# A change to a kernel

A Trainium2 kernel in raw Bass. Each change is traced through the code before it is run; then its result is given, and at the end why.

## The inputs

From the reference program:

~~~python
kernel_name = 'mk_gnn_resnorm_d2_gnn_r8_756aa2'
~~~

The reference program's inputs, by name, type and shape:

~~~text
x: float32 [12500, 256]
src: int32 [212500]
dst: int32 [212500]
edge_attr_4: float32 [212500, 4]
edge_attr_8: float32 [212500, 8]
node_vec1: float32 [12500, 1]
L0_gnn_sc_w0: float32 [64, 64]
L0_gnn_sc_w1: float32 [64, 64]
L0_gnn_lin1_w0: float32 [64, 64]
L0_gnn_lin1_w1: float32 [64, 64]
L0_gnn_fc_w1: float32 [8, 64]
L0_gnn_fc_w2: float32 [64, 256]
L0_gnn_lin2_w00: float32 [64, 64]
L0_gnn_lin2_w01: float32 [64, 64]
L0_gnn_lin2_w10: float32 [64, 64]
L0_gnn_lin2_w11: float32 [64, 64]
L1_gnn_lin_w: float32 [256, 256]
L1_gnn_att: float32 [8, 64]
L1_gnn_ln_w: float32 [256]
L1_gnn_ln_b: float32 [256]
~~~

## The kernel

This version passes the check below. Parts that the changes do not touch are left out, as marked.

~~~python
import math
from contextlib import ExitStack
import concourse.bass as bass
from concourse import mybir
from concourse.alu_op_type import AluOpType as ALU
F32 = mybir.dt.float32
I32 = mybir.dt.int32
ACT = mybir.ActivationFunctionType
AX = mybir.AxisListType.X
P = 128
NODES = 12500
EDGES = 212500
FEAT = 256
MUL = 64
SCALARS = 8
HEADS = 8
HEAD_DIM = FEAT // HEADS
BATCH = 7
BATCHES = 2 * math.ceil(NODES / P / BATCH / 2)
NODE_TILES = BATCHES * BATCH
NODES_PAD = NODE_TILES * P
TILES = 14
HALF = TILES // 2
GROUP = TILES * P
GROUPS = 2 * math.ceil(EDGES / GROUP / 2)
EDGES_PAD = GROUPS * GROUP
PER_ROW = EDGES_PAD // P
WINDOW = 128
# ... lines 29 to 32 left out
AHEAD = 3
HIDDEN_AT, COPY_AT, ADD_AT = 7, 1, 4
NEG = -1e30
# ... lines 36 to 38 left out
NEG_SLOPE = 0.2
# ... lines 40 to 43 left out
def in_pairs(eng, steps, body, peeled=1):
    for i in range(peeled):
        body(i, i == 0, False)
# ... lines 47 to 52 stand in the diff
class Phase:
    def __init__(self, nc, name):
# ... lines 55 to 62 left out
    def sb(self, name, shape, dt=F32):
        return self.stack.enter_context(self.nc.sbuf_tensor(f"{self.name}_{name}", shape, dt))
    def ps(self, name, shape, dt=F32):
        return self.stack.enter_context(self.nc.psum_tensor(f"{self.name}_{name}", shape, dt))
    def sem(self, name):
        s = self.stack.enter_context(self.nc.semaphore(f"{self.name}_{name}"))
        self.sems.append(s)
        return s
# ... lines 71 to 81 left out
            def _(sp):
                sp.dma_start(c["factor"][:], io["node_factor"]).then_inc(loaded, 16)
                with nc.allow_non_contiguous_dma(reason="one destination of each group"):
                    per_group = io["dst"].rearrange("(o g e) -> o g e", o=1, e=GROUP)
                    sp.dma_start(c["first_dst"][:], per_group[:, :, 0]).then_inc(loaded, 16)
                    sp.dma_start(c["last_dst"][:], per_group[:, :, GROUP - 1]).then_inc(loaded, 16)
                sp.wait_ge(loaded, 48)
            @block.gpsimd
            def _(pool):
                nc.gpsimd.iota(c["ramp"][:], [[1, WINDOW]], base=0, channel_multiplier=0,
                               allow_small_or_imprecise_dtypes=True).then_inc(ramped, 1)
                nc.gpsimd.memset(ones[:], 1.0).then_inc(zeroed, 1)
                pool.wait_ge(zeroed, 1)
                nc.gpsimd.affine_select(out=c["ident"][:], in_=ones[:], compare_op=ALU.is_equal, fill=0.0,
                                        base=0, pattern=[[-1, P]], channel_multiplier=1).then_inc(ramped, 1)
                pool.wait_ge(ramped, 2)
# ... lines 98 to 107 left out
                nc.vector.tensor_copy(c["span"][:], c["span_f"][:]).then_inc(made, 1)
                nc.vector.tensor_scalar(c["factor8"][:], c["factor"][:], 1.0 / math.sqrt(MUL), None,
                                        ALU.mult).then_inc(made, 1)
def batch_rows(table, s):
    return table[bass.ds(s * BATCH * P, BATCH * P), :].rearrange("(p j) f -> p (j f)", p=P)
# ... lines 113 to 151 left out
            def _(dve):
                nc.vector.memset(w[:], 0.0).then_inc(zeroed, 1)
                nc.vector.memset(zeros[:], 0.0).then_inc(zeroed, 1)
# ... lines 155 to 195 left out
    span = nc.values_load(c["span"][0:1, 0:1], min_val=0, max_val=NODES_PAD)
# ... lines 197 to 206 left out
    clamped, moved, spread, copied = ph.sem("clamped"), ph.sem("moved"), ph.sem("spread"), ph.sem("copied")
# ... lines 208 to 220 left out
            def _(pe):
                pe.wait_ge(clamped, 1)
                nc.tensor.matmul(bcast[:, 0:GROUPS], c["one_row"][:], c["start_f"][:],
                                 start=True, stop=True).then_inc(spread, 1)
# ... lines 225 to 230 left out
            def _(dve):
                nc.vector.tensor_copy(c["shift"][:], c["first_dst"][:]).then_inc(done, 1)
def convolve_edges(nc, io, c, y, sums):
    with Phase(nc, "conv") as ph:
# ... lines 235 to 237 left out
        ids = ph.sb("ids", [P, 2, 2 * TILES], I32)
        ea = ph.sb("ea", [P, 2, TILES * 4])
        ht = ph.sb("ht", [P, 2, HALF, P])
        xg = ph.sb("xg", [P, 2, TILES, FEAT])
        rel = ph.sb("rel", [P, TILES])
        sel = ph.sb("sel", [P, 2, TILES, WINDOW])
        dots = ph.sb("dots", [P, HALF, 3, MUL])
        dot = ph.sb("dot", [P, 2, HALF, MUL])
        raw = ph.sb("raw", [P, HALF, 5, MUL])
        mids = ph.sb("mids", [P, HALF, 8, MUL])
        agg_s = ph.sb("agg_s", [P, 2, 8 * MUL])
        psum_h = [ph.ps(f"h{b}", [P, 512]) for b in range(2)]
        psum_w = [ph.ps(f"w{n}", [P, 8, MUL]) for n in range(BANKS)]
        psum_a = [ph.ps(f"a{b}", [P, 512]) for b in range(2)]
# ... lines 252 to 265 left out
            def _(sp):
                sp.wait_ge(zeroed, 3)
                for h in range(2):
                    sp.dma_start(fc1[h * SCALARS:(h + 1) * SCALARS, h * MUL:(h + 1) * MUL], io["fc_w1"])\
                        .then_inc(weights_in, 16)
                    sp.dma_start(fc2[h * MUL:(h + 1) * MUL, h], io["fc_w2"]).then_inc(weights_in, 16)
                sp.wait_ge(weights_in, 16 * 4)
        with Phase(nc, "conv_r") as rs:
# ... lines 274 to 277 left out
            rel_done, sel_done, dots_done, dot_part = (rs.sem(n) for n in ("rel", "sel", "dots", "dot_part"))
            dot_done, c_done, raw_done = rs.sem("dot_done"), rs.sem("c_done"), rs.sem("raw_done")
            ad_done, mids_done, agg_done = rs.sem("ad_done"), rs.sem("mids_done"), rs.sem("agg_done")
            copied, added = rs.sem("agg_copied"), rs.sem("added")
            def one_round():
                place()
                with nc.Block() as block:
                    @block.sync
                    def _(sp):
                        def pair(i, first, last):
                            for b in range(2):
# ... lines 289 to 295 left out
                                sp.dma_start(ea[:, b], io["edge_attr"][bass.ds(g, 1)]
                                             .rearrange("o p k -> (o p) k")).then_inc(meta_in[b], 16)
                                sp.dma_start(es[0:2 * SCALARS, b],
                                             io["edge_scalars_t"][:, bass.ds(g * HALF * P, HALF * P)])\
                                    .then_inc(meta_in[b], 16)
# ... lines 301 to 309 stand in the diff
                        def pair(i, first, last):
                            for b in range(2):
                                g = 2 * i + b
                                wait_alone(pool, meta_in[b], 48 * (i + 1))
                                for k in range(TILES):
                                    if not first:
                                        wait_alone(pool, mids_done, TILES * (g - 2) + k + 1)
                                    nc.gpsimd.indirect_dma_start(
                                        xg[:, b, k], None, y,
# ... lines 319 to 330 stand in the diff
                    @block.tensor
# ... lines 332 to 376 left out
                    def _(act):
# ... lines 378 to 387 left out
                        def copy_out(g, b, first):
                            act.wait_ge(agg_done, TILES * (g + 1))
                            if not first:
                                act.wait_ge(added, 16 * (g - 1))
                            nc.scalar.activation(agg_s[:, b], psum_a[b][:], ACT.Copy).then_inc(copied, 1)
                        def pair(i, first, last):
                            if first:
                                silu(0, 0, True)
                            for b in range(2):
                                g = 2 * i + b
                                for k in range(TILES):
# ... lines 399 to 412 stand in the diff
                            if half == 0:
                                dve.wait_ge(meta_in[b], 48 * (i + 1))
# ... lines 415 to 441 left out
                        def pair(i, first, last):
# ... lines 443 to 446 left out
                            for b in range(2):
                                g = 2 * i + b
                                last_g = last and b == 1
                                for k in range(TILES):
# ... lines 451 to 474 left out
                                    if k == 11 and not last_g:
                                        dot_products(g + 1, 1 - b, i + b, 0)
# ... lines 477 to 483 stand in the diff
        w_self = ph.sb("w_self", [P, 2, P])
# ... lines 485 to 498 left out
        std = ph.sb("std", [P, 2, BATCH])
# ... lines 500 to 506 stand in the diff
        psum_t = [ph.ps(f"t{b}", [P, 512]) for b in range(2)]
        psum_p = [ph.ps(f"p{b}", [P, 512]) for b in range(2)]
        zeroed, w_in, w_made, att_out = ph.sem("zeroed"), ph.sem("w_in"), ph.sem("w_made"), ph.sem("att_out")
        x_in = [ph.sem(f"x_in{b}") for b in range(2)]
        stored = [ph.sem(f"stored{b}") for b in range(2)]
# ... lines 512 to 557 left out
            def _(pe):
                pe.wait_ge(w_in, 16 * (14 + 2 * HEADS))
                for r in range(2):
                    for h in range(2):
                        last = nc.tensor.matmul(psum_z[r][:, 0:2 * HEADS], w_proj_t[:, h, r * P:(r + 1) * P],
                                                w_att[:, h], start=(h == 0), stop=(h == 1))
                    last.then_inc(att_done, 1)
# ... lines 565 to 570 left out
        with nc.Block() as block:
            @block.sync
            def _(sp):
                def load(s, b):
                    sp.dma_start(rows[:, b].rearrange("p j q f -> p (j q f)"), batch_rows(sums, s))\
                        .then_inc(x_in[b], 16)
                    sp.dma_start(xt[:, b].rearrange("p c j n -> p c (j n)"),
                                 xt_dram[:, :, bass.ds(s * BATCH * P, BATCH * P)]).then_inc(x_in[b], 16)
# ... lines 579 to 585 stand in the diff
                def pair(i, first, last):
# ... lines 587 to 615 left out
                                mm = nc.tensor.transpose(psum_s[n % 2][:, q], rows[:, b, j, q], c["ident"][:])
# ... lines 617 to 656 left out
            def _(act):
                def pair(i, first, last):
                    def step(t, n, exists):
# ... lines 660 to 676 left out
                        if exists(TURN + 1):
                            b, j = place_of(n - TURN - 1)
                            r = (n - TURN - 1) % 2
# ... lines 680 to 686 stand in the diff
                in_pairs(act, BATCHES, pair, 2)
# ... lines 688 to 726 left out
def source_maxima(nc, io, c, att, scores):
    with Phase(nc, "maxima") as ph:
        src = ph.sb("src", [P, PER_ROW], I32)
        dst = ph.sb("dst", [P, PER_ROW], I32)
        near = ph.sb("near", [P, PER_ROW], I32)
        starts = ph.sb("starts", [P, PER_ROW])
        ends = ph.sb("ends", [P, PER_ROW])
        own = ph.sb("own", [P, HEADS, PER_ROW])
        best = ph.sb("best", [P, HEADS, PER_ROW])
# ... lines 736 to 738 left out
        broken = ph.sb("broken", [P, 1])
        broken8 = ph.sb("broken8", [P, HEADS])
        tail_t = ph.sb("tail_t", [HEADS, P])
        broken_t = ph.sb("broken_t", [HEADS, P])
        chain = ph.sb("chain", [HEADS, P])
        carry_t = ph.sb("carry_t", [HEADS, P])
        carry = ph.sb("carry", [P, HEADS])
# ... lines 746 to 752 left out
        rows_in = [[ph.sem(f"rows_in{b}_{k}") for k in range(TILES)] for b in range(2)]
        idx_done, unpacked, vec, turned = ph.sem("idx_done"), ph.sem("unpacked"), ph.sem("vec"), ph.sem("turned")
# ... lines 755 to 759 left out
        with nc.Block() as block:
# ... lines 761 to 856 left out
            def _(pe):
                for n in range(2):
                    pe.wait_ge(carried, 2 * n + 1)
                    nc.tensor.transpose(psum_t[0:HEADS, 0:P], tail[:], c["ident"][:])
                    nc.tensor.transpose(psum_b[0:HEADS, 0:P], broken8[:], c["ident"][:]).then_inc(turned, 1)
# ... lines 862 to 868 stand in the diff
        ai = ph.sb("ai", [WINDOW, 2, HEADS])
        xg = ph.sb("xg", [P, 2, TILES, FEAT + HEADS])
        agg_s = ph.sb("agg_s", [P, 2, FEAT + HEADS])
        rel = ph.sb("rel", [P, TILES])
        sel = ph.sb("sel", [P, 2, TILES, WINDOW])
        sel_t = ph.sb("sel_t", [WINDOW, TILES, P])
        raw = ph.sb("raw", [P, TILES, 2, HEADS])
        leaky = ph.sb("leaky", [P, TILES, 2, HEADS])
        below = ph.sb("below", [P, TILES, HEADS])
        psum_s = ph.ps("s", [WINDOW, 4, 4, P])
        psum_i = ph.ps("i", [P, 512])
        psum_a = [ph.ps(f"a{b}", [P, 512]) for b in range(2)]
        meta_in = [ph.sem(f"meta_in{b}") for b in range(2)]
        rows_in = [[ph.sem(f"rows_in{b}_{k}") for k in range(TILES)] for b in range(2)]
        rel_done, sel_done, turned = ph.sem("rel_done"), ph.sem("sel_done"), ph.sem("turned")
        turned_copied, ai_done = ph.sem("turned_copied"), ph.sem("ai_done")
        raw_done, leaky_done, below_done, prob_done = (ph.sem(n) for n in ("raw", "leaky", "below", "prob_done"))
        msg_done, agg_done = ph.sem("msg_done"), ph.sem("agg_done")
        copied, added = ph.sem("agg_copied"), ph.sem("added")
        place = place_windows(nc, c, ph, psum_a[0])
        def one_round():
            place()
            with nc.Block() as block:
                @block.sync
                def _(sp):
                    def pair(i, first, last):
                        for b in range(2):
# ... lines 896 to 901 left out
                            sp.dma_start(sc[:, b], scores[bass.ds(g * GROUP, GROUP), :]
                                         .rearrange("(p k) (m h) -> p k m h", p=P, m=2)).then_inc(meta_in[b], 16)
                            at = sp.value_load(c["start_i"][0:1, bass.ds(g, 1)], min_val=0, max_val=NODES_PAD)
                            sp.dma_start(ai[:, b], att[bass.ds(at, WINDOW), HEADS:2 * HEADS]).then_inc(meta_in[b], 16)
# ... lines 906 to 914 stand in the diff
                    def pair(i, first, last):
                        for b in range(2):
                            g = 2 * i + b
                            wait_alone(pool, meta_in[b], 48 * (i + 1))
# ... lines 919 to 934 stand in the diff
                @block.tensor
                def _(pe):
                    def turn(g, b, first):
                        wait_alone(pe, sel_done, g + 1)
                        if not first:
                            wait_alone(pe, turned_copied, g)
                        for k in range(TILES):
                            last_mm = nc.tensor.transpose(psum_s[:, k // 4, k % 4], sel[:, b, k], c["ident"][:])
                        last_mm.then_inc(turned, 1)
# ... lines 944 to 971 left out
                def _(act):
                    def turn_out(g, first):
                        act.wait_ge(turned, g + 1)
                        if not first:
                            act.wait_ge(ai_done, g)
                        for q in range(math.ceil(TILES / 4)):
# ... lines 978 to 985 stand in the diff
                    def copy_out(g, b, first):
                        act.wait_ge(agg_done, TILES * (g + 1))
                        if not first:
                            act.wait_ge(added, 16 * (g - 1))
                        nc.scalar.activation(agg_s[:, b], psum_a[b][:, 0:FEAT + HEADS], ACT.Copy).then_inc(copied, 1)
# ... lines 991 to 1007 stand in the diff
                        dve.wait_ge(meta_in[b], 48 * (i + 1))
                        nc.vector.tensor_scalar(rel[:], ids[:, b, TILES:2 * TILES], c["start_b"][:, bass.ds(g, 1)],
                                                None, ALU.subtract).then_inc(rel_done, 1)
# ... lines 1011 to 1032 left out
                    def pair(i, first, last):
# ... lines 1034 to 1036 left out
                        for b in range(2):
                            g = 2 * i + b
                            last_g = last and b == 1
                            for k in range(TILES):
# ... lines 1041 to 1049 left out
                                if k == TILES - 1 and not last_g:
                                    logits(g + 1, 1 - b, False)
# ... lines 1052 to 1057 stand in the diff
        ones = ph.sb("ones", [1, P])
        ln_wb = ph.sb("ln_wb", [P, 2, FEAT])
# ... lines 1060 to 1075 left out
        rows_in = [ph.sem(f"rows_in{b}") for b in range(2)]
        x_in = [ph.sem(f"x_in{b}") for b in range(2)]
        stored = [ph.sem(f"stored{b}") for b in range(2)]
# ... lines 1079 to 1083 left out
        flat = "p j f -> p (j f)"
# ... lines 1085 to 1092 left out
                def store(s, b):
                    wait_alone(sp, out_done, s + 1)
                    sp.dma_start(batch_rows(out_dram, s), res[:, b].rearrange(flat)).then_inc(stored[b], 16)
# ... lines 1096 to 1108 left out
            def _(pe):
                pe.wait_ge(ln_in, 32)
                pe.wait_ge(one_set, 1)
                nc.tensor.matmul(psum_ln[:], ones[:], ln_row[:], start=True, stop=True).then_inc(ln_spread, 1)
            @block.gpsimd
            def _(pool):
                def pair(i, first, last):
                    for b in range(2):
                        s = 2 * i + b
                        wait_alone(pool, u_done, s + 1)
                        if not first:
                            wait_alone(pool, elu_done, s - 1)
                        nc.gpsimd.tensor_scalar(low[:, b], u[:, b], 0.0, None, ALU.min).then_inc(low_done, 1)
                in_pairs(pool, BATCHES, pair)
# ... lines 1123 to 1206 left out
def gnn(nc, io, out):
    def scratch(name, shape):
        return nc.dram_tensor(name, shape, F32, kind="Internal").ap()
    y = scratch("y_rows", [NODES_PAD, FEAT])
# ... lines 1211 to 1217 stand in the diff
        def keep(name, shape, dt=F32):
# ... lines 1219 to 1228 left out
        constants(nc, io, c)
# ... lines 1230 to 1239 stand in the diff
    a = {k: np.ascontiguousarray(v) for k, v in inputs.items()}
# ... lines 1241 to 1250 left out
    dst_before = np.concatenate([np.full(1, -1, dst.dtype), dst[:-1]])
    dst_after = np.concatenate([dst[1:], np.full(1, -1, dst.dtype)])
    grouped = (GROUPS, P, TILES)
    scalars = edges(a["edge_attr_8"], 0).reshape(GROUPS, P, 2, HALF, SCALARS).transpose(2, 4, 0, 3, 1)
    return {
        "x": x, "x_t": np.ascontiguousarray(x[:, order].reshape(BATCHES, P, BATCH, FEAT).transpose(3, 0, 2, 1))
        .reshape(FEAT, NODES_PAD),
        "node_factor": np.ascontiguousarray(factor.reshape(BATCHES, P, BATCH).transpose(1, 0, 2))
# ... lines 1259 to 1264 stand in the diff
        "lin1_w0": a["L0_gnn_lin1_w0"], "lin1_w1": a["L0_gnn_lin1_w1"],
# ... lines 1266 to 1272 left out
def kernel(**inputs):
# ... lines 1274 to 1277 left out
    io = {name[3:-5]: nc.dram_tensor(name, v.shape, mybir.dt.from_np(v.dtype), kind="ExternalInput").ap()
# ... lines 1279 to 1283 left out
~~~

## The check

Each version is built for the chip and then run in the instruction-level simulator with its race detector on. The run must end, and the outputs must be finite and agree with the reference within bounds. A version can fail by a data race, a semaphore race, a deadlock, NaN or inf, wrong values, a read of memory that it has not written, or a refusal by the build. The simulator fills memory that was never written with NaN and refuses most reads of bytes that still belong to an earlier tile.

## Change 1, to the kernel above

~~~diff
--- before.py
+++ after.py
@@ -47,6 +47,8 @@
     with eng.Fori(peeled, steps // 2 - 1) as i:
         body(i, False, False)
     body(steps // 2 - 1, False, True)
+def is_pair(i, n):
+    return type(i) is int and i == n
 def wait_alone(eng, sem, value):
     eng.wait_ge(sem, value)
     eng.nop(nofuse=True)
@@ -301,9 +303,10 @@
                         in_pairs(sp, GROUPS, pair)
                     @block.gpsimd
                     def _(pool):
-                        def add_sums(g, b):
+                        def add_sums(g, b, first):
                             wait_alone(pool, copied, g + 1)
-                            wait_alone(pool, added, 16 * g)
+                            if not first:
+                                wait_alone(pool, added, 16 * g)
                             at = pool.value_load(c["start_i"][0:1, bass.ds(g, 1)], min_val=0, max_val=NODES_PAD)
                             pool.dma_start(sums[bass.ds(at, WINDOW), :], agg_s[:, b], accum_op=ALU.add)\
                                 .then_inc(added, 16)
@@ -319,12 +322,12 @@
                                         bass.IndirectOffsetOnAxis(ids[:, b, k:k + 1], 0))\
                                         .then_inc(rows_in[b][k], 16)
                                     if k == ADD_AT and not first:
-                                        add_sums(g - 2, b)
+                                        add_sums(g - 2, b, b == 0 and is_pair(i, 1))
                             if last:
-                                add_sums(GROUPS - 2, 0)
-                                add_sums(GROUPS - 1, 1)
+                                add_sums(GROUPS - 2, 0, False)
+                                add_sums(GROUPS - 1, 1, False)
                                 pool.wait_ge(added, 16 * GROUPS)
-                        in_pairs(pool, GROUPS, pair)
+                        in_pairs(pool, GROUPS, pair, 2)
                         for b in range(2):
                             for k in range(TILES):
                                 pool.wait_ge(rows_in[b][k], 16 * GROUPS // 2)
@@ -399,14 +402,14 @@
                                     if k == HIDDEN_AT + 1 and not (last and b == 1):
                                         silu(g + 1, 1 - b, first and b == 0)
                                     if k == COPY_AT and not (first and b == 0):
-                                        copy_out(g - 1, 1 - b, first)
+                                        copy_out(g - 1, 1 - b, first or (b == 0 and is_pair(i, 1)))
                                     act.wait_ge(raw_done, TILES * g + k + 1)
                                     s = k % HALF
                                     nc.scalar.activation(mids[:, s, 0:4], raw[:, s, 0:4], ACT.Copy,
                                                          scale=ea[:, b, 4 * k:4 * k + 1]).then_inc(ad_done, 1)
                             if last:
                                 copy_out(GROUPS - 1, 1, False)
-                        in_pairs(act, GROUPS, pair)
+                        in_pairs(act, GROUPS, pair, 2)
                     @block.vector
                     def _(dve):
                         def select(g, b, i, half, first):
@@ -477,7 +480,7 @@
                         in_pairs(dve, GROUPS, pair)
                 rs.clear()
             rounds(nc, c, one_round)
-def end_convolution(nc, io, c, sums, x1, xp, att):
+def end_convolution(nc, io, c, sums, x1, xpa, att):
     TURN = 2 * BATCH - 1
     PAIR = 2 * BATCH
     with Phase(nc, "mid") as ph:
@@ -500,7 +503,7 @@
         rstd = ph.sb("rstd", [P, 2, BATCH])
         out = ph.sb("out", [P, 2, BATCH, FEAT])
         out_t = ph.sb("out_t", [P, 2, 2, P])
-        proj = ph.sb("proj", [P, 2, BATCH, FEAT])
+        proj = ph.sb("proj", [P, 2, BATCH, FEAT + HEADS])
         proj_a = ph.sb("proj_a", [P, 2, BATCH, 2 * HEADS])
         psum_s = [ph.ps(f"s{b}", [P, 4, P]) for b in range(2)]
         psum_z = [ph.ps(f"z{b}", [P, 512]) for b in range(2)]
@@ -579,7 +582,7 @@
                     sp.dma_start(xn[:, b].rearrange("p j f -> p (j f)"), batch_rows(io["x"], s)).then_inc(x_in[b], 16)
                 def store_proj(s, b):
                     wait_alone(sp, p_copied, BATCH * (s + 1))
-                    sp.dma_start(batch_rows(xp, s), proj[:, b].rearrange("p j f -> p (j f)"))\
+                    sp.dma_start(batch_rows(xpa, s), proj[:, b].rearrange("p j f -> p (j f)"))\
                         .then_inc(proj_stored[b], 16)
                     sp.dma_start(batch_rows(att, s), proj_a[:, b].rearrange("p j f -> p (j f)"))\
                         .then_inc(proj_stored[b], 16)
@@ -680,7 +683,7 @@
                             act.wait_ge(p_done, t - TURN)
                             if j == 0 and exists(TURN + 1 + PAIR):
                                 act.wait_ge(proj_stored[b], 32 * (i + (n - TURN - 1) // PAIR))
-                            nc.scalar.activation(proj[:, b, j], psum_p[r][:, 0:FEAT], ACT.Copy)
+                            nc.scalar.activation(proj[:, b, j], psum_p[r][:, 0:FEAT + HEADS], ACT.Copy)
                             nc.scalar.activation(proj_a[:, b, j], psum_p[r][:, FEAT:FEAT + 2 * HEADS], ACT.Copy)\
                                 .then_inc(p_copied, 1)
                     steps(i, first, last, step)
@@ -862,7 +865,7 @@
                     pe.wait_ge(carried, 2 * n + 2)
                     nc.tensor.transpose(psum_c[:, 0:HEADS], carry_t[:], c["ident"][0:HEADS, 0:HEADS])\
                         .then_inc(turned, 1)
-def attend_edges(nc, io, c, xp, att, scores, sums):
+def attend_edges(nc, io, c, xpa, att, scores, sums):
     with Phase(nc, "att") as ph:
         ids = ph.sb("ids", [P, 2, 2 * TILES], I32)
         sc = ph.sb("sc", [P, 2, TILES, 2, HEADS])
@@ -906,9 +909,10 @@
                     in_pairs(sp, GROUPS, pair)
                 @block.gpsimd
                 def _(pool):
-                    def add_sums(g, b):
+                    def add_sums(g, b, first):
                         wait_alone(pool, copied, g + 1)
-                        wait_alone(pool, added, 16 * g)
+                        if not first:
+                            wait_alone(pool, added, 16 * g)
                         at = pool.value_load(c["start_i"][0:1, bass.ds(g, 1)], min_val=0, max_val=NODES_PAD)
                         pool.dma_start(sums[bass.ds(at, WINDOW), :], agg_s[:, b], accum_op=ALU.add)\
                             .then_inc(added, 16)
@@ -919,16 +923,16 @@
                             for k in range(TILES):
                                 if not first:
                                     wait_alone(pool, agg_done, TILES * (g - 2) + k + 1)
-                                nc.gpsimd.indirect_dma_start(xg[:, b, k, 0:FEAT], None, xp,
+                                nc.gpsimd.indirect_dma_start(xg[:, b, k], None, xpa,
                                                              bass.IndirectOffsetOnAxis(ids[:, b, k:k + 1], 0))\
                                     .then_inc(rows_in[b][k], 16)
                                 if k == ADD_AT and not first:
-                                    add_sums(g - 2, b)
+                                    add_sums(g - 2, b, b == 0 and is_pair(i, 1))
                         if last:
-                            add_sums(GROUPS - 2, 0)
-                            add_sums(GROUPS - 1, 1)
+                            add_sums(GROUPS - 2, 0, False)
+                            add_sums(GROUPS - 1, 1, False)
                             pool.wait_ge(added, 16 * GROUPS)
-                    in_pairs(pool, GROUPS, pair)
+                    in_pairs(pool, GROUPS, pair, 2)
                     for b in range(2):
                         for k in range(TILES):
                             pool.wait_ge(rows_in[b][k], 16 * GROUPS // 2)
@@ -978,8 +982,10 @@
                             size = min(4, TILES - 4 * q)
                             last = nc.scalar.activation(sel_t[:, 4 * q:4 * q + size], psum_s[:, q, 0:size], ACT.Copy)
                         last.then_inc(turned_copied, 1)
-                    def exponent(g, b, first):
+                    def exponent(g, b, i, first):
                         act.wait_ge(below_done, g + 1)
+                        for k in range(TILES):
+                            act.wait_ge(rows_in[b][k], 16 * (i + 1))
                         if not first:
                             act.wait_ge(agg_done, TILES * (g - 1))
                         nc.scalar.activation(xg[:, b, :, FEAT:], below[:], ACT.Exp).then_inc(prob_done, 1)
@@ -991,17 +997,17 @@
                     def pair(i, first, last):
                         if first:
                             turn_out(0, True)
-                            exponent(0, 0, True)
+                            exponent(0, 0, 0, True)
                         for b in range(2):
                             g = 2 * i + b
                             if not (first and b == 0):
-                                copy_out(g - 1, 1 - b, first)
+                                copy_out(g - 1, 1 - b, first or (b == 0 and is_pair(i, 1)))
                             if not (last and b == 1):
                                 turn_out(g + 1, False)
-                                exponent(g + 1, 1 - b, first and b == 0)
+                                exponent(g + 1, 1 - b, i + b, first and b == 0)
                         if last:
                             copy_out(GROUPS - 1, 1, False)
-                    in_pairs(act, GROUPS, pair)
+                    in_pairs(act, GROUPS, pair, 2)
                 @block.vector
                 def _(dve):
                     def select(g, b, i, first):
@@ -1052,6 +1058,341 @@
                     in_pairs(dve, GROUPS, pair)
             ph.clear()
         rounds(nc, c, one_round)
+def attend_in_order(nc, io, c, xpa, att, sums):
+    LINE = TILES + 2
+    WIDE = FEAT + HEADS
+    with Phase(nc, "ord") as ph:
+        ids = ph.sb("ids", [P, 2, 2 * TILES], I32)
+        near = ph.sb("near", [P, 2, 2, TILES], I32)
+        ai = ph.sb("ai", [WINDOW, 2, HEADS])
+        xg = ph.sb("xg", [P, 2, TILES, WIDE])
+        agg_s = ph.sb("agg_s", [P, 2, WIDE])
+        rel = ph.sb("rel", [P, TILES])
+        sel = ph.sb("sel", [P, 2, TILES, WINDOW])
+        sel_t = ph.sb("sel_t", [WINDOW, TILES, P])
+        row_no = ph.sb("row_no", [P, 1])
+        step_f = ph.sb("step_f", [P, GROUPS])
+        hand = ph.sb("hand", [P, GROUPS])
+        hand_col = ph.sb("hand_col", [P, 2])
+        first_row = ph.sb("first_row", [1, P])
+        change = ph.sb("change", [P, 2, TILES])
+        any_change = ph.sb("any_change", [P, 2])
+        broken = ph.sb("broken", [P, 2, HEADS])
+        marks = ph.sb("marks", [P, 2, HEADS, LINE])
+        own = ph.sb("own", [P, HEADS, LINE])
+        ahead = ph.sb("ahead", [P, HEADS, LINE])
+        back = ph.sb("back", [P, HEADS, LINE])
+        best = ph.sb("best", [P, HEADS, LINE])
+        chain_f = ph.sb("chain_f", [HEADS, 2, P + 1])
+        chain_b = ph.sb("chain_b", [HEADS, P + 1])
+        broken_t = ph.sb("broken_t", [HEADS, 2, P])
+        raw = ph.sb("raw", [P, TILES, 2, HEADS])
+        leaky = ph.sb("leaky", [P, TILES, 2, HEADS])
+        below = ph.sb("below", [P, TILES, HEADS])
+        last_top = ph.sb("last_top", [P, 2, HEADS])
+        drop = ph.sb("drop", [1, HEADS])
+        shrink = ph.sb("shrink", [1, HEADS])
+        carry = ph.sb("carry", [1, WIDE])
+        psum_s = ph.ps("s", [WINDOW, 4, 4, P])
+        psum_i = ph.ps("i", [P, 512])
+        psum_m = ph.ps("m", [P, 4, P])
+        psum_a = [ph.ps(f"a{b}", [P, 512]) for b in range(2)]
+        meta_in = [ph.sem(f"meta_in{b}") for b in range(2)]
+        rows_in = [[ph.sem(f"rows_in{b}_{k}") for k in range(TILES)] for b in range(2)]
+        numbered, stepped, set_up = ph.sem("numbered"), ph.sem("stepped"), ph.sem("set_up")
+        rel_done, sel_done, turned = ph.sem("rel_done"), ph.sem("sel_done"), ph.sem("turned")
+        turned_copied, ai_done = ph.sem("turned_copied"), ph.sem("ai_done")
+        changes, broke, prepared = ph.sem("changes"), ph.sem("broke"), ph.sem("prepared")
+        own_done, ends_done, ends_turned = ph.sem("own_done"), ph.sem("ends_done"), ph.sem("ends_turned")
+        started, chained, carries = ph.sem("started"), ph.sem("chained"), ph.sem("carries")
+        best_done, ahead_done, own_carried = ph.sem("best_done"), ph.sem("ahead_done"), ph.sem("own_carried")
+        raw_done, leaky_done, below_done, prob_done = (ph.sem(n) for n in ("raw", "leaky", "below", "prob_done"))
+        top_done, handed, drop_part, drop_done = (ph.sem(n) for n in ("top_done", "handed", "drop_part", "drop_done"))
+        shrunk, carry_done = ph.sem("shrunk"), ph.sem("carry_done")
+        msg_done, agg_done, summed = ph.sem("msg_done"), ph.sem("agg_done"), ph.sem("summed")
+        copied, stored = ph.sem("agg_copied"), ph.sem("stored")
+        line = "p h k -> p (h k)"
+        handed_rows = psum_m[0:1].rearrange("o q f -> o (q f)")
+        spread_carries = psum_m[:].rearrange("p q f -> p (q f)")
+        place_windows(nc, c, ph, psum_a[0])()
+        with nc.Block() as block:
+            @block.gpsimd
+            def _(pool):
+                nc.gpsimd.iota(row_no[:], [[0, 1]], base=0, channel_multiplier=1,
+                               allow_small_or_imprecise_dtypes=True).then_inc(numbered, 1)
+            @block.vector
+            def _(dve):
+                nc.vector.memset(hand[:], 0.0)
+                nc.vector.memset(marks[:], NEG)
+                nc.vector.memset(own[:], NEG)
+                nc.vector.memset(chain_b[:], NEG)
+                nc.vector.memset(chain_f[:], NEG)
+                nc.vector.tensor_copy(first_row[:], c["ident"][0:1, :]).then_inc(set_up, 1)
+                nc.vector.tensor_tensor(step_f[:, 1:], c["start_b"][:, 1:], c["start_b"][:, 0:GROUPS - 1],
+                                        ALU.subtract).then_inc(stepped, 1)
+                dve.wait_ge(stepped, 1)
+                dve.wait_ge(set_up, 1)
+                dve.wait_ge(numbered, 1)
+                nc.vector.tensor_scalar(hand[:, 1:], step_f[:, 1:], row_no[:], None, ALU.is_equal)\
+                    .then_inc(set_up, 1)
+        with nc.Block() as block:
+            @block.sync
+            def _(sp):
+                def store(g, b, first):
+                    wait_alone(sp, copied, g + 1)
+                    if not first:
+                        wait_alone(sp, stored, 16 * g)
+                    at = sp.value_load(c["start_i"][0:1, bass.ds(g, 1)], min_val=0, max_val=NODES_PAD)
+                    sp.dma_start(sums[bass.ds(at, WINDOW), :], agg_s[:, b]).then_inc(stored, 16)
+                def pair(i, first, last):
+                    for b in range(2):
+                        g = 2 * i + b
+                        if not first:
+                            wait_alone(sp, msg_done, TILES * (g - 1))
+                            wait_alone(sp, ai_done, g - 1)
+                        sp.dma_start(ids[:, b], io["ids"][bass.ds(g, 1)].rearrange("o p k -> (o p) k"))\
+                            .then_inc(meta_in[b], 16)
+                        sp.dma_start(near[:, b].rearrange("p d k -> p (d k)"),
+                                     io["near"][bass.ds(g, 1)].rearrange("o p k -> (o p) k")).then_inc(meta_in[b], 16)
+                        at = sp.value_load(c["start_i"][0:1, bass.ds(g, 1)], min_val=0, max_val=NODES_PAD)
+                        sp.dma_start(ai[:, b], att[bass.ds(at, WINDOW), HEADS:2 * HEADS]).then_inc(meta_in[b], 16)
+                        if not first:
+                            store(g - 2, b, b == 0 and is_pair(i, 1))
+                    if last:
+                        store(GROUPS - 2, 0, False)
+                        store(GROUPS - 1, 1, False)
+                        sp.wait_ge(stored, 16 * GROUPS)
+                in_pairs(sp, GROUPS, pair, 2)
+            @block.gpsimd
+            def _(pool):
+                def pair(i, first, last):
+                    for b in range(2):
+                        g = 2 * i + b
+                        wait_alone(pool, meta_in[b], 48 * (i + 1))
+                        for k in range(TILES):
+                            if not first:
+                                wait_alone(pool, agg_done, TILES * (g - 2) + k + 1)
+                            nc.gpsimd.indirect_dma_start(xg[:, b, k], None, xpa,
+                                                         bass.IndirectOffsetOnAxis(ids[:, b, k:k + 1], 0))\
+                                .then_inc(rows_in[b][k], 16)
+                in_pairs(pool, GROUPS, pair)
+                for b in range(2):
+                    for k in range(TILES):
+                        pool.wait_ge(rows_in[b][k], 16 * GROUPS // 2)
+            @block.tensor
+            def _(pe):
+                def turn(g, b, first):
+                    wait_alone(pe, sel_done, g + 1)
+                    if not first:
+                        wait_alone(pe, turned_copied, g)
+                    for k in range(TILES):
+                        last_mm = nc.tensor.transpose(psum_s[:, k // 4, k % 4], sel[:, b, k], c["ident"][:])
+                    last_mm.then_inc(turned, 1)
+                def spread(g, b, i, first):
+                    pe.wait_ge(turned_copied, g + 1)
+                    pe.wait_ge(meta_in[b], 48 * (i + 1))
+                    if not first:
+                        pe.wait_ge(raw_done, g)
+                    for k in range(TILES):
+                        last_mm = nc.tensor.matmul(psum_i[:, k * HEADS:(k + 1) * HEADS], sel_t[:, k], ai[:, b],
+                                                   start=True, stop=True, skip_group_check=True)
+                    last_mm.then_inc(ai_done, 1)
+                def carry_maxima(g, first, second):
+                    wait_alone(pe, prepared, g + 1)
+                    wait_alone(pe, ends_done, g + 1)
+                    if not first and not second:
+                        wait_alone(pe, carry_done, g - 1)
+                    for d, of in enumerate((ahead[:, :, TILES], back[:, :, 1])):
+                        nc.tensor.transpose(psum_m[0:HEADS, 2 * d], of, c["ident"][:])
+                        last_mm = nc.tensor.transpose(psum_m[0:HEADS, 2 * d + 1], broken[:, d], c["ident"][:])
+                    last_mm.then_inc(ends_turned, 1)
+                    wait_alone(pe, chained, g + 1)
+                    for d, of in enumerate((chain_f[:, g_buffer[0], 0:P], chain_b[:, 1:P + 1])):
+                        last_mm = nc.tensor.transpose(spread_carries[:, d * HEADS:(d + 1) * HEADS], of,
+                                                      c["ident"][0:HEADS, 0:HEADS])
+                    last_mm.then_inc(carries, 1)
+                g_buffer = [0]
+                def hand_on(g, b):
+                    pe.wait_ge(best_done, g + 1)
+                    pe.wait_ge(copied, g)
+                    pe.wait_ge(top_done, g)
+                    nc.tensor.matmul(handed_rows[:, 0:WIDE], hand_col[:, b:b + 1], agg_s[:, 1 - b],
+                                     start=True, stop=True, skip_group_check=True)
+                    nc.tensor.matmul(handed_rows[:, WIDE:WIDE + HEADS], c["ident"][:, P - 1:P], last_top[:, 1 - b],
+                                     start=True, stop=True, skip_group_check=True).then_inc(handed, 1)
+                def pair(i, first, last):
+                    if first:
+                        turn(0, 0, True)
+                        spread(0, 0, 0, True)
+                    for b in range(2):
+                        g = 2 * i + b
+                        last_g = last and b == 1
+                        g_buffer[0] = b
+                        carry_maxima(g, first and b == 0, first and b == 1)
+                        if not (first and b == 0):
+                            hand_on(g, b)
+                        for k in range(TILES):
+                            if k == 0 and not first:
+                                pe.wait_ge(copied, g - 1)
+                            pe.wait_ge(msg_done, TILES * g + k + 1)
+                            nc.tensor.matmul(psum_a[b][:, 0:WIDE], sel[:, b, k], xg[:, b, k], start=(k == 0),
+                                             stop=(k == TILES - 1 and first and b == 0),
+                                             skip_group_check=True).then_inc(agg_done, 1)
+                            if k == 3 and not last_g:
+                                turn(g + 1, 1 - b, False)
+                            if k == 8 and not last_g:
+                                spread(g + 1, 1 - b, i + b, False)
+                        if first and b == 0:
+                            pe.wait_ge(agg_done, TILES)
+                            pe.nop().then_inc(summed, 1)
+                        else:
+                            pe.wait_ge(carry_done, g)
+                            nc.tensor.matmul(psum_a[b][:, 0:WIDE], first_row[:], carry[:], start=False, stop=True,
+                                             skip_group_check=True).then_inc(summed, 1)
+                in_pairs(pe, GROUPS, pair)
+            @block.scalar
+            def _(act):
+                def turn_out(g, first):
+                    act.wait_ge(turned, g + 1)
+                    if not first:
+                        act.wait_ge(ai_done, g)
+                    for q in range(math.ceil(TILES / 4)):
+                        size = min(4, TILES - 4 * q)
+                        last = nc.scalar.activation(sel_t[:, 4 * q:4 * q + size], psum_s[:, q, 0:size], ACT.Copy)
+                    last.then_inc(turned_copied, 1)
+                def copy_out(g, b, free):
+                    act.wait_ge(summed, g + 1)
+                    if not free:
+                        act.wait_ge(stored, 16 * (g - 1))
+                    nc.scalar.activation(agg_s[:, b], psum_a[b][:, 0:WIDE], ACT.Copy).then_inc(copied, 1)
+                def pair(i, first, last):
+                    if first:
+                        turn_out(0, True)
+                    for b in range(2):
+                        g = 2 * i + b
+                        act.wait_ge(below_done, g + 1)
+                        nc.scalar.activation(xg[:, b, :, FEAT:], below[:], ACT.Exp).then_inc(prob_done, 1)
+                        if not (first and b == 0):
+                            act.wait_ge(drop_done, g)
+                            nc.scalar.activation(shrink[:], drop[:], ACT.Exp).then_inc(shrunk, 1)
+                        if not (last and b == 1):
+                            turn_out(g + 1, False)
+                        copy_out(g, b, first)
+                in_pairs(act, GROUPS, pair)
+            @block.vector
+            def _(dve):
+                def prepare(g, b, i, first):
+                    dve.wait_ge(meta_in[b], 48 * (i + 1))
+                    nc.vector.tensor_scalar(rel[:], ids[:, b, TILES:2 * TILES], c["start_b"][:, bass.ds(g, 1)],
+                                            None, ALU.subtract).then_inc(rel_done, 1)
+                    nc.vector.tensor_tensor(
+                        change[:], ids[:, b, TILES:2 * TILES].unsqueeze(1).to_broadcast([P, 2, TILES]), near[:, b],
+                        ALU.not_equal).then_inc(changes, 1)
+                    dve.wait_ge(rel_done, g + 1)
+                    if not first:
+                        dve.wait_ge(agg_done, TILES * (g - 1))
+                    nc.vector.tensor_tensor(sel[:, b], rel[:].unsqueeze(2).to_broadcast([P, TILES, WINDOW]),
+                                            c["ramp"][:].unsqueeze(1).to_broadcast([P, TILES, WINDOW]),
+                                            ALU.is_equal).then_inc(sel_done, 1)
+                    dve.wait_ge(changes, g + 1)
+                    nc.vector.tensor_reduce(any_change[:], change[:], AX, ALU.max).then_inc(broke, 1)
+                    for d in range(2):
+                        nc.vector.tensor_scalar(marks[:, d, :, 1:TILES + 1],
+                                                change[:, d:d + 1].to_broadcast([P, HEADS, TILES]), NEG, None,
+                                                ALU.mult)
+                    nc.vector.tensor_copy(hand_col[:, b:b + 1], hand[:, bass.ds(g, 1)])
+                    dve.wait_ge(broke, g + 1)
+                    nc.vector.tensor_scalar(broken[:], any_change[:].unsqueeze(2).to_broadcast([P, 2, HEADS]), NEG,
+                                            None, ALU.mult).then_inc(prepared, 1)
+                def scan(to, of, d, initial=NEG):
+                    step = -1 if d else 1
+                    return nc.vector.tensor_tensor_scan(
+                        to[:].rearrange(line)[:, ::step], marks[:, d].rearrange(line)[:, ::step],
+                        of[:].rearrange(line)[:, ::step], initial, ALU.add, ALU.max)
+                def maxima(g, b, i, first):
+                    for k in range(TILES):
+                        dve.wait_ge(rows_in[b][k], 16 * (i + 1))
+                    nc.vector.memset(own[:, :, ::LINE - 1], NEG)
+                    nc.vector.tensor_copy(own[:, :, 1:TILES + 1],
+                                          xg[:, b, :, FEAT:].rearrange("p k h -> p h k")).then_inc(own_done, 1)
+                    dve.wait_ge(own_done, g + 1)
+                    dve.wait_ge(prepared, g + 1)
+                    scan(ahead, own, 0)
+                    scan(back, own, 1).then_inc(ends_done, 1)
+                    if first:
+                        nc.vector.memset(chain_f[:, b, 0:1], NEG).then_inc(started, 1)
+                    else:
+                        nc.vector.tensor_copy(chain_f[:, b, 0:1], chain_f[:, 1 - b, P:P + 1]).then_inc(started, 1)
+                    dve.wait_ge(ends_turned, g + 1)
+                    nc.vector.tensor_copy(broken_t[:], psum_m[0:HEADS, 1::2]).then_inc(started, 1)
+                    dve.wait_ge(started, 2 * g + 2)
+                    nc.vector.tensor_tensor_scan(chain_f[:, b, 1:P + 1], broken_t[:, 0], psum_m[0:HEADS, 0],
+                                                 chain_f[:, b, 0:1], ALU.add, ALU.max)
+                    nc.vector.tensor_tensor_scan(chain_b[:, P - 1::-1], broken_t[:, 1, ::-1],
+                                                 psum_m[0:HEADS, 2, ::-1], NEG, ALU.add,
+                                                 ALU.max).then_inc(chained, 1)
+                    dve.wait_ge(carries, g + 1)
+                    nc.vector.tensor_copy(own[:, :, 0], spread_carries[:, 0:HEADS]).then_inc(own_carried, 1)
+                    dve.wait_ge(own_carried, g + 1)
+                    scan(ahead, own, 0).then_inc(ahead_done, 1)
+                    dve.wait_ge(ahead_done, 2 * g + 1)
+                    nc.vector.tensor_copy(ahead[:, :, LINE - 1], spread_carries[:, HEADS:2 * HEADS])\
+                        .then_inc(ahead_done, 1)
+                    dve.wait_ge(ahead_done, 2 * g + 2)
+                    scan(best, ahead, 1).then_inc(best_done, 1)
+                def logits(g, b, first):
+                    dve.wait_ge(ai_done, g + 1)
+                    dve.wait_ge(best_done, g + 1)
+                    mine = psum_i[:, 0:TILES * HEADS].rearrange("p (k h) -> p k h", k=TILES)
+                    nc.vector.tensor_tensor(raw[:, :, 0], mine, xg[:, b, :, FEAT:], ALU.add)
+                    nc.vector.tensor_tensor(raw[:, :, 1], mine,
+                                            best[:, :, 1:TILES + 1].rearrange("p h k -> p k h"),
+                                            ALU.add).then_inc(raw_done, 1)
+                    dve.wait_ge(raw_done, g + 1)
+                    flat = "p k m h -> p (k m h)"
+                    nc.vector.scalar_tensor_tensor(out=leaky[:].rearrange(flat), in0=raw[:].rearrange(flat),
+                                                   scalar=NEG_SLOPE, in1=raw[:].rearrange(flat), op0=ALU.mult,
+                                                   op1=ALU.max).then_inc(leaky_done, 1)
+                    dve.wait_ge(leaky_done, g + 1)
+                    if not first:
+                        dve.wait_ge(prob_done, g)
+                    nc.vector.tensor_tensor(below[:], leaky[:, :, 0], leaky[:, :, 1],
+                                            ALU.subtract).then_inc(below_done, 1)
+                    nc.vector.tensor_copy(last_top[:, b], leaky[:, TILES - 1, 1]).then_inc(top_done, 1)
+                    if not first:
+                        dve.wait_ge(handed, g)
+                        nc.vector.tensor_tensor(drop[:], handed_rows[:, WIDE:WIDE + HEADS], leaky[0:1, 0, 1],
+                                                ALU.subtract).then_inc(drop_part, 1)
+                        dve.wait_ge(drop_part, g)
+                        nc.vector.tensor_scalar(drop[:], drop[:], 0.0, None, ALU.min).then_inc(drop_done, 1)
+                def scale_carry(g):
+                    dve.wait_ge(shrunk, g)
+                    nc.vector.tensor_tensor(
+                        carry[:, 0:FEAT].rearrange("o (h d) -> o h d", h=HEADS),
+                        handed_rows[:, 0:FEAT].rearrange("o (h d) -> o h d", h=HEADS),
+                        shrink[:].unsqueeze(2).to_broadcast([1, HEADS, HEAD_DIM]), ALU.mult)
+                    nc.vector.tensor_tensor(carry[:, FEAT:], handed_rows[:, FEAT:WIDE], shrink[:],
+                                            ALU.mult).then_inc(carry_done, 1)
+                def pair(i, first, last):
+                    if first:
+                        prepare(0, 0, 0, True)
+                    for b in range(2):
+                        g = 2 * i + b
+                        first_g = first and b == 0
+                        maxima(g, b, i, first_g)
+                        logits(g, b, first_g)
+                        for k in range(TILES):
+                            if k == 0:
+                                dve.wait_ge(prob_done, g + 1)
+                            x = xg[:, b, k, 0:FEAT].rearrange("p (h d) -> p h d", h=HEADS)
+                            nc.vector.tensor_tensor(
+                                x, x, xg[:, b, k, FEAT:].unsqueeze(2).to_broadcast([P, HEADS, HEAD_DIM]),
+                                ALU.mult).then_inc(msg_done, 1)
+                            if k == 2 and not (last and b == 1):
+                                prepare(g + 1, 1 - b, i + b, first_g)
+                            if k == 5 and not first_g:
+                                scale_carry(g)
+                in_pairs(dve, GROUPS, pair)
 def end_attention(nc, io, c, heads, x1, out_dram):
     with Phase(nc, "end") as ph:
         ln_row = ph.sb("ln_row", [1, 2 * FEAT])
@@ -1211,7 +1552,7 @@
     sums = scratch("sum_rows", [TABLE, 8 * MUL])
     heads = scratch("head_rows", [TABLE, FEAT + HEADS])
     x1 = scratch("x1_rows", [NODES_PAD, FEAT])
-    xp = scratch("xp_rows", [NODES_PAD, FEAT])
+    xpa = scratch("xpa_rows", [NODES_PAD, FEAT + HEADS])
     att = scratch("att_rows", [TABLE, 2 * HEADS])
     scores = scratch("score_rows", [EDGES_PAD, 2 * HEADS])
     with ExitStack() as ctx:
@@ -1230,10 +1571,16 @@
         project_sources(nc, io, c, y, [sums, heads])
         start_windows(nc, c, "start0")
         convolve_edges(nc, io, c, y, sums)
-        end_convolution(nc, io, c, sums, x1, xp, att)
-        source_maxima(nc, io, c, att, scores)
+        end_convolution(nc, io, c, sums, x1, xpa, att)
         start_windows(nc, c, "start1")
-        attend_edges(nc, io, c, xp, att, scores, heads)
+        span = nc.values_load(c["span"][0:1, 0:1], min_val=0, max_val=NODES_PAD)
+        with nc.If(span < WINDOW):
+            nc.all_engine_barrier()
+            attend_in_order(nc, io, c, xpa, att, heads)
+        with nc.Else():
+            nc.all_engine_barrier()
+            source_maxima(nc, io, c, att, scores)
+            attend_edges(nc, io, c, xpa, att, scores, heads)
         end_attention(nc, io, c, heads, x1, out)
 def laid_out(inputs):
     import numpy as np
@@ -1259,6 +1606,7 @@
         .reshape(P, NODE_TILES),
         "src": src, "dst": dst, "dst_before": dst_before, "dst_after": dst_after,
         "ids": np.ascontiguousarray(np.concatenate([src.reshape(grouped), dst.reshape(grouped)], axis=2)),
+        "near": np.ascontiguousarray(np.concatenate([dst_before.reshape(grouped), dst_after.reshape(grouped)], axis=2)),
         "edge_attr": np.ascontiguousarray(edges(a["edge_attr_4"], 0).reshape(GROUPS, P, TILES * 4)),
         "edge_scalars_t": np.ascontiguousarray(scalars).reshape(2 * SCALARS, EDGES_PAD // 2),
         "sc_w0": a["L0_gnn_sc_w0"], "sc_w1": a["L0_gnn_sc_w1"],
~~~

### Trace

1. The hunks in order.
 - `is_pair` is added.
 - Convolution: `add_sums` and `copy_out` skip a wait on `added`. Pool and Activation peel two pairs.
 - `end_convolution`: `proj` rows grow to 264 columns, stored to `xpa`.
 - `attend_edges`: the gather fills all of `xg[:, b, k]`. `exponent` waits on `rows_in`, and the same `added` skips appear.
 - `attend_in_order` is new: four banks `psum_s`, one each `psum_i` and `psum_m`, two `psum_a`, and about 65 semaphores.
 - `gnn` branches on `span < WINDOW`. `laid_out` adds `near`.

2. Do the skipped waits matter? `add_sums(0, 0, ...)` runs at i=1, b=0, where the old wait was `added >= 0`. `copy_out(1, ...)` at i=1, b=0 waited for 16*(1-1)=0. Both were empty. With two peeled pairs i=1 is a Python int, so `is_pair` holds; group 1's add still waits for 16. Closed.

3. `proj` and `xpa`: `psum_p[r][:, 0:FEAT + HEADS]` lies inside the columns already read up to 272. The store moves 7*264 elements per partition to a table 264 wide. SBUF grows 448 bytes. The first 8 of the 16 extra columns are the source part, since `ai` uses `HEADS:2 * HEADS`.

4. `attend_edges`: the gather now also writes the columns that `Exp` writes. `exponent(g + 1, 1 - b, i + b, ...)` waits 16*(i+b+1) on all 14 semaphores: group 1 gives 16, group 2 gives 32. The gather of g waits on `agg_done` of g-2, which follows that group's exponent. Ordered both ways.

5. Space in the new phase: `xg` 29568 B, `sel` 14336, `sel_t` 7168, and the rest about 12 KiB, far below the limit. PSUM: 4+1+1+2 = 8 banks exactly; `place_windows` borrows `psum_a[0]`.

6. `psum_m` is shared by end transposes, spread carries and `handed_rows` (272 columns). Can a write meet a read? `carry_maxima(g)` waits `carry_done >= g-1` from g=2 on; `carry_done` is raised once per group from 1, so group g-1's hand is consumed. Group 1 waits `ends_done >= 2`, after group 0's `best`. The second transposes wait for `chained`, raised by the later scan. `hand_on(g)` waits `best_done >= g+1`, after both reads of `spread_carries`. DVE reads handed rows after `handed >= g`. Closed for groups 0, 1, 2 and the middle.

7. `agg_s`: Activation writes buffer b for g after `stored >= 16*(g-1)`, so store g-2 has landed. `hand_on(g-1)` also reads that buffer, and `summed >= g+1` is raised by PE later; the Trainium skill's tensor-engine page says matmuls complete in program order. Stores are serialised by `stored >= 16*g`, so no wait is met by a mixture.

8. Small buffers.
 - `last_top` and `hand_col` of buffer 1-b are rewritten after DVE has waited `handed`.
 - `carry` for g+1 is rewritten after `ends_turned >= g+2`, which PE raises after its `first_row` matmul of g.
 - `drop` is rewritten after `shrunk >= g`.
 - `broken` is rewritten after `ends_turned`.
 - `below` waits `prob_done >= g`.
 - `sel[:, b]` of group 2 waits `agg_done >= 14`.
 - `ids`, `near`, `ai` reload after `msg_done >= 14*(g-1)` and `ai_done >= g-1`.

9. Same-engine dependences on DVE: the skill's vector page warns that program order alone does not make a read after write safe. The waits found include `stepped`, `rel_done`, `changes`, `broke`, `prepared`, `own_done`, `started >= 2*g+2`, `own_carried`, `ahead_done` 2g+1 and 2g+2, `best_done`, `raw_done`, `leaky_done`, `drop_part`. `chain_f[:, 1 - b, P:P + 1]` is read after `carries` of the previous group. The setup memsets end at `set_up` and a block end. No gap.

10. Is there a cycle? Group 0: DVE `prepare(0)` gives `sel_done`; PE turns; Activation copies; PE spreads; DVE `maxima(0)` meets `carry_maxima(0)`. In a middle group g, `prepare(g+1)` at k=2 needs metadata g+1, which needs messages through g-1 and store g-2, already copied. PE turns at k=3 after that. Activation does `Exp`, then `shrink` (`drop_done` precedes the messages), then `turn_out(g+1)`. `scale_carry` at k=5 needs only `shrunk`. `spread(g+1)` at k=8 needs `turn_out(g+1)`, free by then. `copy_out(g)` needs `summed`, which needs `carry_done`. At the last group the g+1 calls are skipped. No cycle.

11. Accumulation: `psum_a[b]` starts at k=0; interleaved turns and spreads use other banks, so their start flags do not clear it. The carry matmul uses start=False on the same quadrants and columns. Group 0 raises `summed` by a nop, but after `agg_done >= 14`. k=0 of g waits `copied >= g-1`.

12. Values: edges are p*14+k. `marks` column 0 and 15 are NEG, so heads do not mix. Forward: carry in column 0 is `chain_f[p]`, seeded across groups. Backward: `chain_b[p+1]` goes to column 15. All edges of one destination in a group share one top, and `below` is at most 0. The next group's top can only rise for that destination, so `shrink = exp(min(drop, 0))` rescales numerator and denominator. If the destination changes, the handed row holds no edges and is zero, or no row matches.

13. Does plain store lose sums? With sorted destinations group g can share only row `start_g` with earlier groups, and that row arrives by the hand-on at row `step_f`. Whether the clamp in `place_windows` ever moves a start is left out.

14. First reads: column 0 of `step_f` is unwritten but unread; `hand` column 0 is memset. `broken_t` takes slots 1 and 3 of `psum_m`, both written. Scans read one PSUM input each, as the PSUM page requires. `near` is stacked in the layout that the load expects. GpSimd touches no PSUM.

15. Weighing: no fault follows from the printed lines. The riskiest access is PE rewriting `psum_m` for group g+1, closed by `wait_alone(pe, carry_done, g - 1)`. Residual risk lies in the clearing on phase exit, the window clamp and the branch builder, all unseen. The forecast is a pass.

Verdict before the run: it passes the check (chance of passing: 77 in 100).

### Result

The version passed the check.

## Why change 1 passed

A near version was refused by the build:

~~~text
AssertionError: tensor_tensor_scan: data0 and data1 cannot both be in PSUM
  line 1393, in _: in_pairs(dve, GROUPS, pair)
  line 46, in in_pairs: body(i, i == 0, False)
  line 1380, in pair: maxima(g, b, i, first_g)
  line 1327, in maxima: nc.vector.tensor_tensor_scan(chain_f[:, b, 1:P + 1], psum_m[0:HEADS, 1], psum_m[0:HEADS, 0],
~~~

From that version to this one:

~~~diff
--- before.py
+++ after.py
@@ -1086,4 +1086,5 @@
         chain_f = ph.sb("chain_f", [HEADS, 2, P + 1])
         chain_b = ph.sb("chain_b", [HEADS, P + 1])
+        broken_t = ph.sb("broken_t", [HEADS, 2, P])
         raw = ph.sb("raw", [P, TILES, 2, HEADS])
         leaky = ph.sb("leaky", [P, TILES, 2, HEADS])
@@ -1323,9 +1324,10 @@
                     else:
                         nc.vector.tensor_copy(chain_f[:, b, 0:1], chain_f[:, 1 - b, P:P + 1]).then_inc(started, 1)
-                    dve.wait_ge(started, g + 1)
                     dve.wait_ge(ends_turned, g + 1)
-                    nc.vector.tensor_tensor_scan(chain_f[:, b, 1:P + 1], psum_m[0:HEADS, 1], psum_m[0:HEADS, 0],
+                    nc.vector.tensor_copy(broken_t[:], psum_m[0:HEADS, 1::2]).then_inc(started, 1)
+                    dve.wait_ge(started, 2 * g + 2)
+                    nc.vector.tensor_tensor_scan(chain_f[:, b, 1:P + 1], broken_t[:, 0], psum_m[0:HEADS, 0],
                                                  chain_f[:, b, 0:1], ALU.add, ALU.max)
-                    nc.vector.tensor_tensor_scan(chain_b[:, P - 1::-1], psum_m[0:HEADS, 3, ::-1],
+                    nc.vector.tensor_tensor_scan(chain_b[:, P - 1::-1], broken_t[:, 1, ::-1],
                                                  psum_m[0:HEADS, 2, ::-1], NEG, ALU.add,
                                                  ALU.max).then_inc(chained, 1)
@@ -1574,6 +1576,8 @@
         span = nc.values_load(c["span"][0:1, 0:1], min_val=0, max_val=NODES_PAD)
         with nc.If(span < WINDOW):
+            nc.all_engine_barrier()
             attend_in_order(nc, io, c, xpa, att, heads)
         with nc.Else():
+            nc.all_engine_barrier()
             source_maxima(nc, io, c, att, scores)
             attend_edges(nc, io, c, xpa, att, scores, heads)
~~~

The near version broke at the chain across partitions in `maxima`: the end values and the break marks both arrive in `psum_m` by transposes, and a scan needs both. The near version passed `psum_m[0:HEADS, 1]` and `psum_m[0:HEADS, 0]` to one `tensor_tensor_scan`, and the builder answered "data0 and data1 cannot both be in PSUM".

The deciding rule comes from that message. The Trainium skill's PSUM page supports it: a VectorE instruction may take at most one tensor input from PSUM, and the second is read as zeros with no error.

Here `nc.vector.tensor_copy(broken_t[:], psum_m[0:HEADS, 1::2])` moves slots 1 and 3 to SBUF, so the forward scan takes `broken_t[:, 0]` with slot 0 and the backward scan `broken_t[:, 1, ::-1]` with slot 2. Each has one PSUM input.

The copy adds a second increment of `started` per group, and `dve.wait_ge(started, 2 * g + 2)` counts it: 2 for group 0, 4 for group 1. That wait covers both `broken_t` and the seed in `chain_f[:, b, 0:1]`. The old `g + 1` would no longer cover both.

The near diff also adds `nc.all_engine_barrier()` to both branches. The message says nothing of it, and the build stopped before any run, so whether the barriers are needed is not shown.

On a chip. No chip run of this version is shown, and a pass in the simulator leaves that open.

The trace in hindsight. The forecast was right. Step 14 decided it with "Scans read one PSUM input each", and step 9 listed `started >= 2*g+2`, the count that orders the copy. Step 15 named another access as riskiest, the rewriting of `psum_m`; its `carry_done` wait does hold from group 2 on.

One figure is low: step 5, "the rest about 12 KiB". With `GROUPS` = 120, the remaining SBUF buffers add to 13,416 bytes, 13.1 KiB, still far from the limit.

Steps 13 and 15 left doubts on unprinted lines: the clamp, the clearing on phase exit and the branch builder. The pass settles them for the checked inputs only; which branch those took is not printed.

To carry over. When a scan or other two-input VectorE instruction takes transposed results, check that at most one tensor input lies in PSUM. If a copy to SBUF is put in for that, recount the semaphore it increments against the wait before the scan.
